# A change to a kernel

A Trainium2 kernel in raw Bass. Each change is traced through the code before it is run; then its result is given, and at the end why.

## The inputs

From the reference program:

~~~python
kernel_name = 'mk_adj_resnorm_d2_adj_r2_5c8205'
~~~

The reference program's inputs, by name, type and shape:

~~~text
x: float32 [2048, 256]
adj: int32 [2048, 2048]
nodemask: int32 [2048]
L0_gnn_h_target: float32 [2048, 256]
L0_gnn_ln1_scale: float32 [256]
L0_gnn_ln1_bias: float32 [256]
L0_gnn_Wq: float32 [256, 256]
L0_gnn_bq: float32 [256]
L0_gnn_Wk: float32 [256, 256]
L0_gnn_bk: float32 [256]
L0_gnn_Wv: float32 [256, 256]
L0_gnn_bv: float32 [256]
L0_gnn_Wo: float32 [256, 256]
L0_gnn_bo: float32 [256]
L0_gnn_ln2_scale: float32 [256]
L0_gnn_ln2_bias: float32 [256]
L0_gnn_W1: float32 [256, 1024]
L0_gnn_W2: float32 [1024, 256]
L1_gnn_W_w: float32 [256, 256]
L1_gnn_W_b: float32 [256]
L1_gnn_a: float32 [64, 1]
~~~

## The kernel

This version passes the check below. Parts that the changes do not touch are left out, as marked.

~~~python
import concourse.bass as bass
from concourse import mybir
from contextlib import ExitStack
P = 128
N = 2048
D = 256
H = 8
HD = D // H
NT = N // P
NC = D // P
FF = 4 * D
NF = FF // P
VW = HD + 1
PAIRS = NT // 2
NU = NT * NT
NV = NU + 6
NS = 2 * H
EPS = 1e-5
NEG = -1e30
EMPTY = -1e29
SLOPE = 0.2
AR = 4
def build(nc, ln1_sc, ln1_bc, bqc_d, Wbc, x, h_target, adj_s, nodemask, ln1_s, ln1_b, Wq, Wk, bk, Wv, bv, Wo, bo,
          ln2_s, ln2_b, W1, W2, Ww, WwT, Wb, att_a, out):
    f32, bf16, i32 = mybir.dt.float32, mybir.dt.bfloat16, mybir.dt.int32
    ALU, ACT, AX = mybir.AluOpType, mybir.ActivationFunctionType, mybir.AxisListType
    ds = bass.ds
    with ExitStack() as ctx:
        def sb(name, shape, dt=f32):
            return ctx.enter_context(nc.sbuf_tensor(name, shape, dt))
        def pb(name, shape):
            return ctx.enter_context(nc.psum_tensor(name, shape, f32))
        def sem(name):
            return ctx.enter_context(nc.semaphore(name))
        xs = sb("xs", [P, NT, D])
        ht = sb("ht", [P, NT, D])
        krows = sb("krows", [P, NT, D])
        vrows = sb("vrows", [P, NT, H * VW])
        qT = sb("qT", [P, NT, NC, P])
        macc = sb("macc", [P, NT, H])
        vmean = sb("vmean", [P, D])
        k_dram = [nc.dram_tensor(f"k_dram{l}", (N, D), f32).ap() for l in range(2)]
        v_dram = [nc.dram_tensor(f"v_dram{l}", (N, H * VW), f32).ap() for l in range(2)]
# ... lines 44 to 70 left out
        before = sb("before", [P, P], bf16)
        nhalf = sb("nhalf", [P, 2 * NT])
# ... lines 73 to 83 left out
        stats = sb("stats", [P, 4, 6])
        mv = sb("mv", [P, 2 * NT, 2])
        mv4 = sb("mv4", [P, 4, 2])
        ve = sb("ve", [P, 2 * NT])
        rstd = sb("rstd", [P, 2 * NT])
# ... lines 89 to 122 left out
        ctx = whole
        Oacc = sb("Oacc", [P, NT, H * VW])
        ctx = ExitStack()
        urow = [sb(f"urow{r}", [P, 2], i32) for r in range(2)]
# ... lines 127 to 134 left out
        Z = [sb(f"Z{r}", [P, H * P]) for r in range(2)]
        Y = sb("Y", [P, H * P])
        Pr = [sb(f"Pr{r}", [P, H * P]) for r in range(2)]
        PTs = [sb(f"PTs{r}", [P, H * P]) for r in range(2)]
        mu = sb("mu", [P, H])
        old = [sb(f"old{r}", [P, H]) for r in range(2)]
        dm = [sb(f"dm{r}", [P, H]) for r in range(2)]
        ea = [sb(f"ea{r}", [P, H]) for r in range(2)]
        ctx.close()
        ctx = ExitStack()
        e8 = sb("e8", [P, NT, H])
        w8 = sb("w8", [P, NT, H])
        l8 = sb("l8", [P, NT, H])
        ctxr = sb("ctxr", [P, 2, D])
        tmpr = sb("tmpr", [P, 2, D])
        z = sb("z", [P, 2, D])
        y = sb("y", [P, 2, D])
        yx = sb("yx", [P, 2, D])
        ctxT = sb("ctxT", [P, 2, NC, P])
        yT = sb("yT", [P, NC, 2, P])
        h1 = sb("h1", [P, NF, 2 * P])
        x1s = sb("x1s", [P, 2, D])
        x1T = sb("x1T", [P, 2, NC, P])
        qrow = sb("qrow", [P, 2, D])
        ctx.close()
        ctx = whole
# ... lines 161 to 166 left out
        adj_ld = [sem(f"adj_ld{r}") for r in range(AR)]
        adj_used, consts, dconsts, waug = sem("adj_used"), sem("consts"), sem("dconsts"), sem("waug")
        ve_ready, rstd_ready = sem("ve_ready"), sem("rstd_ready")
        xn_ready, xn_used, ht_done = sem("xn_ready"), sem("xn_used"), sem("ht_done")
        tx_ready, hT_ready, hT_used = sem("tx_ready"), sem("hT_ready"), sem("hT_used")
# ... lines 172 to 179 left out
        carrier = sem("carrier")
        out_done = sem("out_done")
        S = []
        for l in range(2):
            S.append({n: sem(f"{n}_{l}") for n in (
                "k_got0", "k_got1", "v_got0", "v_got1", "m_got0", "m_got1", "q_got0", "q_got1",
                "listed", "vlisted", "mask_ready", "kt_ready", "kt_done", "s_ready", "s_free",
                "y_ready", "z_ready", "exp_done", "ea_done", "pt_ready", "pt_done",
                "pv_done", "merged", "q_clear")})
        M = [{n: sem(f"{n}_m{l}") for n in (
            "w8_ready", "ctx_ready", "ctxT_ready", "ctxT_done", "wo_ready", "ve_ready",
            "rstd_ready", "y_ready", "yT_ready", "yT_done", "h1_ready", "h1_done", "ff_ready",
            "yx_ready", "x1_ready", "x1T_ready", "x1T_done", "h_ready", "h_done",
            "qrT_ready", "qT_done", "neg_ready", "exp_ready", "out_ready")} for l in range(2)]
        block = ctx.enter_context(nc.Block())
        def meet(e, k):
            e.drain().then_inc(phase, 1)
            e.wait_ge(phase, 5 * k)
        def load4(engine, table, p, top):
            return nc.values_load_multi_w_load_instructions(
                table[0:1, ds(p, 1), :].rearrange("o p f -> o (p f)"), engines=[engine], min_val=0,
                max_val=top)[1]
        def wait_alone(e, semaphore, value):
            e.wait_ge(semaphore, value)
            e.sem_inc(carrier, 1)
        def heads(ap, w):
            return ap.rearrange("p (h w) -> p h w", w=w)
        def values(ap):
            return heads(ap, VW)[:, :, 0:HD]
        def store_rows(g, l, j, n):
            g.dma_start(k_dram[l].rearrange("(p a) w -> p a w", a=NT)[:, ds(j, n), :],
                        krows[:, ds(j, n), :]).then_inc(kv_stored[l], 16)
            g.dma_start(v_dram[l].rearrange("(p a) w -> p a w", a=NT)[:, ds(j, n), :],
                        vrows[:, ds(j, n), :]).then_inc(kv_stored[l], 16)
        SMALL = 16 * 15
        def sync_attention(sp, l):
            s = S[l]
            np_ = sp.value_load(npair[0:1, 0:1], min_val=1, max_val=NU // 2)
            def bring(u, r, j):
                sp.wait_ge(s["s_ready"], u + 1)
                for a in range(4):
                    rows = slice(HD * a, HD * a + HD)
                    sp.dma_start(qz[r][rows, a:H:4, :],
                                 qT[rows, ds(j, 1), :, :].rearrange("p o c t -> p (o c) t")
                                 ).then_inc(s[f"q_got{r}"], 16)
            sp.wait_ge(s["q_clear"], 1)
            tiles = load4(mybir.EngineType.SP, tile4, 0, NT - 1)
            bring(0, 0, tiles[2])
            bring(1, 1, tiles[3])
            with sp.Fori(0, np_) as p:
                tiles = load4(mybir.EngineType.SP, tile4, p + 1, NT - 1)
                bring(p * 2 + 2, 0, tiles[2])
                bring(p * 2 + 3, 1, tiles[3])
            for r in range(2):
                wait_alone(sp, s[f"q_got{r}"], (np_ + 1) * 64)
        @block.sync
        def _(sp):
            sp.dma_start(xs[:, :, :], x.rearrange("(p a) d -> p a d", a=NT)).then_inc(ld_x, 16)
            sp.dma_start(ht[:, :, :], h_target.rearrange("(p a) d -> p a d", a=NT)).then_inc(ld_h, 16)
            adj_v = adj_s.rearrange("(p i j) a -> p i (j a)", i=NT, j=NT)
            for r in range(AR):
                sp.dma_start(adjb[r][:, :], adj_v[:, r, :]).then_inc(adj_ld[r], 16)
            with sp.Fori(1, NT // AR) as it:
                for r in range(AR):
                    sp.wait_ge(adj_used, it * AR + (r + 1 - AR))
                    sp.dma_start(adjb[r][:, :], adj_v[:, ds(it * AR + r, 1), :].rearrange(
                        "p i n -> p (i n)")).then_inc(adj_ld[r], 16)
            meet(sp, 1)
            sync_attention(sp, 0)
            meet(sp, 2)
            with sp.Fori(0, PAIRS) as i:
                sp.wait_ge(M[0]["h_done"], i * 2 + 2)
                store_rows(sp, 1, i * 2, 2)
            sp.wait_ge(kv_stored[1], 32 * PAIRS)
            meet(sp, 3)
            sync_attention(sp, 1)
            meet(sp, 4)
            sp.wait_ge(out_done, 16 * NT // 2)
        def pool_attention(g, l):
            s = S[l]
            np_ = g.value_load(npair[0:1, 0:1], min_val=1, max_val=NU // 2)
            def sources(u, r, c):
                wait_alone(g, s["mask_ready"], u + 1)
                wait_alone(g, s["kt_ready"], u + 1)
                g.tensor_copy(urow[r][:, 0:1], srow[:, ds(c, 1)])
                g.tensor_copy(uinv[r][:, :], invalid[:, ds(c, 1)])
                g.tensor_copy(urow[r][:, 1:2], mrow[:, ds(c, 1)]).then_inc(s["listed"], 1)
                wait_alone(g, s["listed"], u + 1)
                g.indirect_dma_start(Mg[r][:, :], None, adj_s,
                                     bass.IndirectOffsetOnAxis(ap=urow[r][:, 1:2], axis=0)
                                     ).then_inc(s[f"m_got{r}"], 16)
                g.indirect_dma_start(Kg[r][:, :], None, k_dram[l],
                                     bass.IndirectOffsetOnAxis(ap=urow[r][:, 0:1], axis=0)
                                     ).then_inc(s[f"k_got{r}"], 16)
            def gather_values(r):
                g.indirect_dma_start(Vg[r][:, :], None, v_dram[l],
                                     bass.IndirectOffsetOnAxis(ap=vrow[r][:, 0:1], axis=0)
                                     ).then_inc(s[f"v_got{r}"], 16)
            def source_values(u, r, c):
                wait_alone(g, s["pv_done"], u + 1)
                g.tensor_copy(vrow[r][:, 0:1], srow[:, ds(c, 1)]).then_inc(s["vlisted"], 1)
                wait_alone(g, s["vlisted"], u + 2)
                gather_values(r)
            for r in range(2):
                last = g.memset(qz[r][:, :, :], 0.0)
            last.then_inc(s["q_clear"], 1)
            g.memset(PTs[1][:, :], 0.0)
            g.memset(vrow[1][:, :], 0).then_inc(s["vlisted"], 1)
            wait_alone(g, s["vlisted"], 1)
            gather_values(1)
            first = g.value_load(npair[0:1, 3:4], min_val=0, max_val=NU)
            sources(0, 0, first)
            columns = load4(mybir.EngineType.Pool, col4, 0, NU)
            sources(1, 1, columns[0])
            source_values(0, 0, first)
            sources(2, 0, columns[1])
            third = g.value_load(npair[0:1, 1:2], min_val=0, max_val=NU)
            sources(3, 1, third)
            with g.Fori(0, np_) as p:
                columns = load4(mybir.EngineType.Pool, col4, p, NU)
                sources(p * 2 + 4, 0, columns[2])
                source_values(p * 2 + 1, 1, columns[0])
                sources(p * 2 + 5, 1, columns[3])
                source_values(p * 2 + 2, 0, columns[1])
            for n in ("m_got", "k_got"):
                for r in range(2):
                    wait_alone(g, s[f"{n}{r}"], (np_ + 2) * 16)
            for r in range(2):
                wait_alone(g, s[f"v_got{r}"], (np_ + 1) * 16)
        @block.gpsimd
        def _(g):
# ... lines 311 to 327 left out
            g.drain()
            g.affine_select(out=identf[:, :], in_=identf[:, :], compare_op=ALU.not_equal, fill=1.0,
                            base=0, pattern=[[-1, P]], channel_multiplier=1)
            g.affine_select(out=before[:, :], in_=before[:, :], compare_op=ALU.is_ge, fill=0.0,
                            base=-1, pattern=[[1, P]], channel_multiplier=-1)
            g.drain().then_inc(consts, 1)
            g.wait_ge(ve_ready, 1)
            g.tensor_tensor(rstd[:, :], ve[:, :], nhalf[:, :], ALU.pow).then_inc(rstd_ready, 1)
            g.wait_ge(ld_small, SMALL)
            g.drain().then_inc(ht_done, 2)
            g.tensor_tensor(bobc[:, :], bobc[:, :], b1bc[:, :], ALU.add)
            g.drain()
            with g.Fori(0, NT // AR) as it:
                for k in range(AR):
                    j = it * AR + k
                    row = ht[:, ds(j, 1), :].rearrange("p o d -> p (o d)")
                    g.wait_ge(xn_ready, j + 1)
                    g.tensor_tensor(row, xn[k % 2][:, 1, :], s1bc[:, :], ALU.mult)
                    g.drain().then_inc(ht_done, 1)
                    g.tensor_tensor(row, row, bobc[:, :], ALU.add)
                wait_alone(g, kv_done, it * AR + (AR + 2))
                store_rows(g, 0, it * AR, AR)
            g.wait_ge(kv_stored[0], 32 * NT // AR)
            meet(g, 1)
            pool_attention(g, 0)
            meet(g, 2)
            g.memset(krows[:, :, :], 0.0)
            g.memset(qrow[:, :, :], 0.0)
            g.drain()
            g.memset(krows[:, :, 0:D:HD], 1.0)
            g.memset(qrow[:, :, 1:D:HD], 1.0)
            g.drain().then_inc(consts, 1)
            m = M[0]
            def average(i):
                for k in range(2):
                    mine = Oacc[:, ds(i * 2 + k, 1), :].rearrange("p o w -> p (o w)")
                    g.tensor_tensor(heads(ctxr[:, k, :], HD), values(mine),
                                    w8[:, ds(i * 2 + k, 1), :].rearrange("p o h -> p (o h)")
                                    .unsqueeze(2).broadcast_to([P, H, HD]), ALU.mult)
                    g.tensor_tensor(heads(tmpr[:, k, :], HD), heads(vmean[:, :], HD),
                                    e8[:, ds(i * 2 + k, 1), :].rearrange("p o h -> p (o h)")
                                    .unsqueeze(2).broadcast_to([P, H, HD]), ALU.mult)
                g.drain()
                g.tensor_tensor(ctxr[:, :, :], ctxr[:, :, :], tmpr[:, :, :], ALU.add
                                ).then_inc(m["ctx_ready"], 1)
            def rsqrt(count):
                g.wait_ge(m["ve_ready"], count)
                g.tensor_tensor(rstd[:, 0:2], ve[:, 0:2], nhalf[:, 0:2], ALU.pow
                                ).then_inc(m["rstd_ready"], 1)
            def residual(i):
                g.wait_ge(m["y_ready"], i + 1)
                g.tensor_tensor(yx[:, :, :], y[:, :, :], xs[:, ds(i * 2, 2), :], ALU.add
                                ).then_inc(m["yx_ready"], 1)
            g.wait_ge(m["w8_ready"], 1)
            average(0)
            rsqrt(1)
            average(1)
            residual(0)
            rsqrt(2)
            with g.Fori(1, PAIRS - 1) as i:
                rsqrt(i * 2 + 1)
                average(i + 1)
                residual(i)
                rsqrt(i * 2 + 2)
            rsqrt(PAIRS * 2 - 1)
            residual(PAIRS - 1)
            rsqrt(PAIRS * 2)
            meet(g, 3)
            pool_attention(g, 1)
            meet(g, 4)
            m = M[1]
            with g.Fori(0, NT // 2) as it:
                g.wait_ge(m["ve_ready"], it + 1)
                g.tensor_tensor(rstd[:, 0:2], ve[:, 0:2], nhalf[:, 0:2], ALU.pow
                                ).then_inc(m["rstd_ready"], 1)
                wait_alone(g, m["out_ready"], it + 1)
                g.dma_start(out.rearrange("(p a) d -> p a d", a=NT)[:, ds(it * 2, 2), :],
                            ht[:, ds(it * 2, 2), :]).then_inc(out_done, 16)
        def bcast(ap):
            return ap.partition_broadcast(P)
        def act_attention(act, l):
            s = S[l]
            np_ = act.value_load(npair[0:1, 0:1], min_val=1, max_val=NU // 2)
            act.drain().then_inc(s["kt_done"], 1)
            act.drain().then_inc(s["exp_done"], 2)
            act.drain().then_inc(s["ea_done"], 1)
            act.drain().then_inc(s["pt_done"], 1)
            act.preload_act_table(ACT.Exp)
            def keys(u, r):
                act.wait_ge(s["kt_ready"], u + 3)
                act.wait_ge(s["s_ready"], u + 1)
                act.activation(KTs[r][:, :], pKT[:, 0:D], ACT.Copy).then_inc(s["kt_done"], 1)
            def slope(u, r):
                act.wait_ge(s["s_ready"], u + 3)
                act.wait_ge(s["s_free"], u + 2)
                act.activation(Y[:, :], pS[r][:, :], ACT.Copy, scale=SLOPE).then_inc(s["y_ready"], 1)
            def weights(u, r):
                act.wait_ge(s["z_ready"], u + 3)
                act.wait_ge(s["pt_ready"], u + 1)
                act.activation(Pr[r][:, :], Z[r][:, :], ACT.Exp).then_inc(s["exp_done"], 1)
                act.activation(ea[r][:, :], dm[r][:, :], ACT.Exp).then_inc(s["ea_done"], 1)
            def transposed(u, r):
                act.wait_ge(s["pt_ready"], u + 3)
                act.wait_ge(s["pv_done"], u + 1)
                act.activation(PTs[r][:, :], pPT[:, :], ACT.Copy).then_inc(s["pt_done"], 1)
            keys(0, 0)
            keys(1, 1)
            if l == 1:
                slope(0, 0)
                slope(1, 1)
            keys(2, 0)
            with act.Fori(0, np_) as p:
                for r in range(2):
                    u = p * 2 + r
                    weights(u, r)
                    if l == 1:
                        slope(u + 2, r)
                    transposed(u, r)
                    keys(u + 3, 1 - r)
        @block.scalar
        def _(act):
            def small(dst, src):
                act.dma_start(dst, src).then_inc(ld_small, 16)
            for c in range(NC):
                rows = slice(P * c, P * c + P)
# ... lines 453 to 479 left out
            with act.Fori(0, NT // 2) as it:
                def scale(j, r):
                    act.wait_ge(tx_ready, j + 1)
                    act.wait_ge(hT_used, j + 1)
                    for i in range(2):
                        for c in range(NC):
                            last = act.activation(
                                hT[r][:, i, c, :], pS[r][:, (2 * i + c) * P:(2 * i + c + 1) * P],
                                ACT.Identity, bias=b1c[:, c:c + 1], scale=s1c[:, c:c + 1])
                    last.then_inc(hT_ready, 1)
                def queries(j, r):
                    act.wait_ge(qp_ready, j + 1)
                    for c in range(NC):
                        last = act.activation(
                            qT[:, ds(j, 1), c, :].rearrange("p o t -> p (o t)"),
                            (pKT, pO)[r][:, c * P:(c + 1) * P],
                            ACT.Identity, bias=bqc[:, c:c + 1], scale=float(HD) ** -0.5)
                    last.then_inc(q_done, 1)
# ... lines 498 to 505 left out
            act.preload_act_table(ACT.Gelu_apprx_tanh)
            def turned(i, src, dst, ready, done):
                act.wait_ge(m[ready], i + 1)
                act.activation(dst, src, ACT.Copy).then_inc(m[done], 1)
            def turned_ctx(i):
                turned(i, pS[0][:, 0:512], ctxT[:, :, :, :].rearrange("p k c t -> p (k c t)"),
                       "ctxT_ready", "ctxT_done")
            def turned_y(i):
                turned(i, pS[1][:, 0:512], yT[:, :, :, :].rearrange("p c k t -> p (c k t)"),
                       "yT_ready", "yT_done")
            def turned_x1(i):
                act.wait_ge(m["x1_ready"], i + 1)
                act.activation(xs[:, ds(i * 2, 2), :], x1s[:, :, :], ACT.Copy)
                turned(i, pKT[:, :], x1T[:, :, :, :].rearrange("p k c t -> p (k c t)"),
                       "x1T_ready", "x1T_done")
            def turned_q(i):
                turned(i, pKT[:, :], qT[:, ds(i * 2, 2), :, :].rearrange("p k c t -> p (k c t)"),
                       "qrT_ready", "qT_done")
            def gelu(i):
                for f in range(NF // 2):
                    act.wait_ge(m["h1_ready"], i * (NF // 2) + (f + 1))
                    act.activation(h1[:, 2 * f:2 * f + 2, :].rearrange("p f t -> p (f t)"),
                                   (pS[1][:, 512:1024], pPT[:, 0:512])[f % 2],
                                   ACT.Gelu_apprx_tanh).then_inc(m["h1_done"], 1)
            act.drain().then_inc(m["qT_done"], 1)
            turned_ctx(0)
            turned_y(0)
            gelu(0)
            turned_ctx(1)
            turned_y(1)
            with act.Fori(1, PAIRS - 1) as i:
                gelu(i)
                turned_x1(i - 1)
                turned_ctx(i + 1)
                turned_y(i + 1)
                turned_q(i - 1)
            gelu(PAIRS - 1)
            turned_x1(PAIRS - 2)
            turned_q(PAIRS - 2)
            turned_x1(PAIRS - 1)
            turned_q(PAIRS - 1)
            meet(act, 3)
            act_attention(act, 1)
            meet(act, 4)
            m = M[1]
            with act.Fori(0, NT // 2) as it:
                act.wait_ge(m["neg_ready"], it + 1)
                act.activation(tmpr[:, :, :], tmpr[:, :, :], ACT.Exp).then_inc(m["exp_ready"], 1)
        def vector_attention(v, l):
            s = S[l]
            np_ = v.value_load(npair[0:1, 0:1], min_val=1, max_val=NU // 2)
            v.memset(macc[:, :, :], NEG)
            v.memset(Oacc[:, :, :], 0.0)
            for r in range(2):
                v.memset(ea[r][:, :], 1.0)
            v.memset(pO[:, 0:H * VW], 0.0)
            v.drain().then_inc(s["mask_ready"], 2)
            v.drain().then_inc(s["s_free"], 2)
            v.drain().then_inc(s["z_ready"], 2)
            def per_tile(a, j):
                return a[:, ds(j, 1), :].rearrange("p o w -> p (o w)")
            def mask(u, r, half):
                v.wait_ge(s[f"m_got{r}"], half * 16 + 16)
                v.wait_ge(s["s_ready"], u + 1)
                v.tensor_scalar(Mb[r][:, :], Mg[r][:, :], 0.0, uinv[r][:, 0:1], ALU.is_equal, ALU.max
                                ).then_inc(s["mask_ready"], 1)
            def leak(u, r):
                v.wait_ge(s["y_ready"], u + 1)
                v.wait_ge(s["exp_done"], u + 1)
                v.tensor_tensor(Z[r][:, :], pS[r][:, :], Y[:, :], ALU.max).then_inc(s["s_free"], 1)
            def add(u, j):
                mine = per_tile(Oacc, j)
                v.wait_ge(s["pv_done"], u + 3)
                v.tensor_tensor(mine, mine, pO[:, 0:H * VW], ALU.add).then_inc(s["merged"], 1)
            def rescale(u, r, j):
                mine = per_tile(Oacc, j)
                v.wait_ge(s["ea_done"], u + 2)
                v.tensor_tensor(heads(mine, VW), heads(mine, VW),
                                ea[r][:, :].unsqueeze(2).broadcast_to([P, H, VW]), ALU.mult)
            def step(u, r, tiles):
# ... lines 586 to 596 left out
                v.tensor_tensor(heads(Z[r][:, :], P), heads(scores[:, :], P),
                                kept.unsqueeze(2).broadcast_to([P, H, P]), ALU.subtract
                                ).then_inc(s["z_ready"], 1)
                add(u - 2, tiles[0])
# ... lines 601 to 604 left out
            if l == 1:
                leak(0, 0)
            with v.Fori(0, np_) as p:
                tiles = load4(mybir.EngineType.DVE, tile4, p, NT - 1)
                for r in range(2):
# ... lines 610 to 615 left out
                v.drain()
                add(np_ * 2 + (r - 2), tiles[r])
        def averaging_weights(v, ready):
            sums = Oacc[:, :, :].rearrange("p j (h w) -> p j h w", w=VW)[:, :, :, HD]
            v.tensor_scalar(e8[:, :, :], macc[:, :, :], EMPTY, None, ALU.is_lt)
            v.drain()
            v.tensor_tensor(l8[:, :, :], e8[:, :, :], sums, ALU.add)
            v.tensor_scalar(w8[:, :, :], e8[:, :, :], -1.0, 1.0, ALU.mult, ALU.add)
            v.drain()
            v.reciprocal(l8[:, :, :], l8[:, :, :])
            v.drain()
            v.tensor_tensor(w8[:, :, :], w8[:, :, :], l8[:, :, :], ALU.mult).then_inc(ready, 1)
        def averages(v, j0, dst):
            for k in range(2):
                j = ds(j0 + k, 1)
                v.tensor_tensor(heads(dst[:, k, :], HD),
                                values(Oacc[:, j, :].rearrange("p o w -> p (o w)")),
                                w8[:, j, :].rearrange("p o h -> p (o h)").unsqueeze(2)
                                .broadcast_to([P, H, HD]), ALU.mult)
                v.tensor_tensor(heads(tmpr[:, k, :], HD), heads(vmean[:, :], HD),
                                e8[:, j, :].rearrange("p o h -> p (o h)").unsqueeze(2)
                                .broadcast_to([P, H, HD]), ALU.mult)
            v.drain()
            v.tensor_tensor(dst[:, :, :], dst[:, :, :], tmpr[:, :, :], ALU.add)
            v.drain()
        def statistics(v, rows, ready):
            v.drain()
            for k in range(2):
                v.bn_stats(stats[:, k, :], rows[:, k, :])
            v.drain()
            for k in range(2):
                v.bn_aggr(mv[:, k, :], stats[:, k, :])
            v.drain()
            v.tensor_scalar(ve[:, 0:2], mv[:, 0:2, 1], EPS, None, ALU.add).then_inc(ready, 1)
        def between(v):
            m = M[0]
            def norm2(i, count):
                v.wait_ge(m["wo_ready"], i + 1)
                v.tensor_tensor(z[:, :, :], pS[0][:, 512:1024].rearrange("p (k d) -> p k d", k=2),
                                ht[:, ds(i * 2, 2), :], ALU.add)
                statistics(v, z, m["ve_ready"])
                v.wait_ge(m["rstd_ready"], count)
                for k in range(2):
                    v.tensor_scalar(y[:, k, :], z[:, k, :], mv[:, k, 0:1], rstd[:, k:k + 1],
                                    ALU.subtract, ALU.mult)
                v.drain()
                for k in range(2):
                    v.scalar_tensor_tensor(y[:, k, :], y[:, k, :], tm[:, ds(i * 2 + k, 1)],
                                           s2bc[:, :], ALU.mult, ALU.mult)
                v.drain()
                for k in range(2):
                    v.scalar_tensor_tensor(y[:, k, :], b2bc[:, :], tm[:, ds(i * 2 + k, 1)],
                                           y[:, k, :], ALU.mult, ALU.add)
                v.drain().then_inc(m["y_ready"], 1)
            def norm3(i, count):
                v.wait_ge(m["yx_ready"], i + 1)
                v.wait_ge(m["ff_ready"], i + 1)
                v.tensor_tensor(z[:, :, :], pPT[:, 512:1024].rearrange("p (k d) -> p k d", k=2),
                                yx[:, :, :], ALU.add)
                statistics(v, z, m["ve_ready"])
                v.wait_ge(m["rstd_ready"], count)
                for k in range(2):
                    v.tensor_scalar(x1s[:, k, :], z[:, k, :], mv[:, k, 0:1], rstd[:, k:k + 1],
                                    ALU.subtract, ALU.mult)
                v.drain().then_inc(m["x1_ready"], 1)
            def values_scores(i):
                for k in range(2):
                    v.wait_ge(m["h_ready"], i * 2 + (k + 1))
                    j, h = i * 2 + k, (pO, pS[1])[k]
                    v.tensor_tensor(values(vrows[:, ds(j, 1), :].rearrange("p o d -> p (o d)")),
                                    heads(h[:, 0:D], HD), heads(bh[:, 0:D], HD), ALU.add)
                    v.tensor_tensor(qrow[:, k, 0:D:HD], h[:, D:D + H], bh[:, D:D + H], ALU.add)
                    v.tensor_tensor(krows[:, ds(j, 1), 1:D:HD].rearrange("p o h -> p (o h)"),
                                    h[:, D + H:D + NS], bh[:, D + H:D + NS], ALU.add)
                    v.drain().then_inc(m["h_done"], 1)
            averaging_weights(v, m["w8_ready"])
            v.wait_ge(ld_late, 16 * 7)
            v.wait_ge(consts, 2)
            norm2(0, 1)
            norm2(1, 2)
            with v.Fori(1, PAIRS - 1) as i:
                norm3(i - 1, i * 2 + 1)
                values_scores(i - 1)
                norm2(i + 1, i * 2 + 2)
            norm3(PAIRS - 2, PAIRS * 2 - 1)
            values_scores(PAIRS - 2)
            norm3(PAIRS - 1, PAIRS * 2)
            values_scores(PAIRS - 1)
            v.wait_ge(vm_ready, 2)
            v.tensor_copy(vmean[:, :], pS[0][:, 0:D])
        def ending(v):
            m = M[1]
            averaging_weights(v, m["w8_ready"])
            v.drain()
            with v.Fori(0, NT // 2) as it:
                j0 = it * 2
                averages(v, j0, ctxr)
                v.tensor_scalar(tmpr[:, :, :], ctxr[:, :, :], 0.0, None, ALU.min
                                ).then_inc(m["neg_ready"], 1)
                v.scalar_tensor_tensor(y[:, :, :].rearrange("p k d -> p (k d)"),
                                       ctxr[:, :, :].rearrange("p k d -> p (k d)"), 0.0,
                                       xs[:, ds(j0, 2), :].rearrange("p k d -> p (k d)"),
                                       ALU.max, ALU.add)
                v.drain()
                v.wait_ge(m["exp_ready"], it + 1)
                v.scalar_tensor_tensor(y[:, :, :].rearrange("p k d -> p (k d)"),
                                       tmpr[:, :, :].rearrange("p k d -> p (k d)"), -1.0,
                                       y[:, :, :].rearrange("p k d -> p (k d)"), ALU.add, ALU.add)
                statistics(v, y, m["ve_ready"])
                v.wait_ge(m["rstd_ready"], it + 1)
                for k in range(2):
                    v.tensor_scalar(ht[:, ds(j0 + k, 1), :].rearrange("p o d -> p (o d)"), y[:, k, :],
                                    mv[:, k, 0:1], rstd[:, k:k + 1], ALU.subtract, ALU.mult)
                v.drain().then_inc(m["out_ready"], 1)
        @block.vector
        def _(v):
            v.wait_ge(ld_x, 16)
            v.wait_ge(ld_h, 16)
            with v.Fori(0, NT // 2) as it:
                for k in range(2):
                    for i, src in enumerate((xs, ht)):
                        v.bn_stats(stats[:, 2 * k + i, :],
                                   src[:, ds(it * 2 + k, 1), :].rearrange("p o d -> p (o d)"))
                v.drain()
                for k in range(4):
                    v.bn_aggr(mv4[:, k, :], stats[:, k, :])
                v.drain()
                v.tensor_copy(mv[:, ds(it * 4, 4), :], mv4[:, :, :])
            v.drain()
            v.tensor_scalar(ve[:, :], mv[:, :, 1], EPS, None, ALU.add).then_inc(ve_ready, 1)
            v.wait_ge(ld_small, SMALL)
            v.tensor_scalar(tm[:, :], nmi[:, :], 1.0, None, ALU.is_equal)
            v.tensor_scalar(bqc[:, :], bqc[:, :], float(HD) ** -0.5, None, ALU.mult)
            v.wait_ge(consts, 1)
            v.tensor_copy(identb[:, :], identf[:, :])
            v.tensor_scalar(negi[:, :, :], identf[:, :].unsqueeze(1).broadcast_to([P, 4, P]), NEG,
                            None, ALU.mult)
            for c in range(NC):
                for q in range(4):
                    rows = slice(HD * q, HD * q + HD)
                    for i in range(2):
                        h = i * H + 4 * c + q
                        v.tensor_copy(ablk[rows, c, h:h + 1], acol[rows, i:i + 1])
            v.tensor_copy(bhm[:, :, :], bhc[:, :].unsqueeze(2).broadcast_to([P, NC, P]))
            v.drain().then_inc(dconsts, 1)
            v.drain().then_inc(kv_done, 2)
            v.wait_ge(rstd_ready, 1)
            with v.Fori(0, NT // AR) as it:
                def normalise(j, r):
                    v.wait_ge(xn_used, j + 1)
                    v.wait_ge(ht_done, j + 1)
                    for i, src in enumerate((xs, ht)):
                        last = v.tensor_scalar(
                            xn[r][:, i, :], src[:, ds(j, 1), :].rearrange("p o d -> p (o d)"),
                            mv[:, ds(j * 2 + i, 1), 0:1].rearrange("p o d -> p (o d)"),
                            rstd[:, ds(j * 2 + i, 1)], ALU.subtract, ALU.mult)
                    last.then_inc(xn_ready, 1)
                def edges(j, k):
                    v.wait_ge(adj_ld[k], it * 16 + 16)
                    v.tensor_reduce(anyf[:, ds(j * NT, NT)],
                                    adjb[k][:, :].rearrange("p (j a) -> p j a", a=P), AX.X, ALU.max,
                                    apply_absolute_value=True).then_inc(adj_used, 1)
                def keys_values(j, r):
                    v.wait_ge(kvp_ready, j + 1)
                    kvp = pPT[:, 512 * r:512 * r + 512]
                    v.scalar_tensor_tensor(krows[:, ds(j, 1), :].rearrange("p o d -> p (o d)"),
                                           kvp[:, 0:D], tm[:, ds(j, 1)], bkv[:, 0:D],
                                           ALU.mult, ALU.add)
                    v.scalar_tensor_tensor(values(vrows[:, ds(j, 1), :].rearrange("p o d -> p (o d)")),
                                           heads(kvp[:, D:2 * D], HD), tm[:, ds(j, 1)],
                                           heads(bkv[:, D:2 * D], HD),
                                           ALU.mult, ALU.add).then_inc(kv_done, 1)
                for half in range(AR // 2):
                    pair = [(it * AR + (2 * half + r), r) for r in range(2)]
# ... lines 790 to 795 left out
            v.drain()
            v.tensor_scalar(any16[:, :], anyf[:, :], 0.0, None, ALU.is_gt).then_inc(any_ready, 1)
            v.wait_ge(pos_ready, 1)
            v.scalar_tensor_tensor(place[:, :], pS[0][:, 512:512 + NU], 1.0, any16[:, :],
# ... lines 800 to 897 left out
        def mean_values(pe):
            for j in range(NT):
                last = pe.matmul(heads(pS[0][:, 0:D], HD), onesm[:, :], values(vrows[:, j, :]),
                                 start=(j == 0), stop=(j == NT - 1))
            last.then_inc(vm_ready, 1)
# ... lines 903 to 909 left out
            def turn_keys(u, r, half):
                pe.wait_ge(s[f"k_got{r}"], half * 16 + 16)
                pe.wait_ge(s["kt_done"], u + 1)
                for c in range(NC):
                    last = pe.transpose(pKT[:, c * P:(c + 1) * P], Kg[r][:, c * P:(c + 1) * P],
                                        identf[:, :])
                last.then_inc(s["kt_ready"], 1)
# ... lines 917 to 930 left out
            def turn_weights(u, r):
                pe.wait_ge(s["exp_done"], u + 3)
                pe.wait_ge(s["pt_done"], u + 1)
                for h in range(H):
                    last = pe.transpose(pPT[:, h * P:(h + 1) * P], Pr[r][:, h * P:(h + 1) * P],
                                        identf[:, :])
                last.then_inc(s["pt_ready"], 1)
            def weigh(u, r, half):
                pe.wait_ge(s["pt_done"], u + 2)
                pe.wait_ge(s[f"v_got{r}"], half * 16 + 16)
                pe.wait_ge(s["merged"], u + 2)
                for h in range(H):
                    last = pe.matmul(pO[:, h * VW:(h + 1) * VW], PTs[r][:, h * P:(h + 1) * P],
                                     Vg[r][:, h * VW:(h + 1) * VW], start=True, stop=True)
                last.then_inc(s["pv_done"], 1)
# ... lines 946 to 958 left out
        def dense(pe):
            m = M[0]
            def turn(dst, rows, order, ready):
                for b, (k, c) in enumerate(order):
                    last = pe.transpose(dst[:, b * P:(b + 1) * P], rows[:, k, c * P:(c + 1) * P],
                                        identf[:, :])
                last.then_inc(ready, 1)
            by_tile = [(k, c) for k in range(2) for c in range(NC)]
            by_chunk = [(k, c) for c in range(NC) for k in range(2)]
            def project_out(i):
                pe.wait_ge(m["ctx_ready"], i + 1)
                turn(pS[0], ctxr, by_tile, m["ctxT_ready"])
                pe.wait_ge(m["ctxT_done"], i + 1)
                for k in range(2):
                    for c in range(NC):
                        last = pe.matmul(pS[0][:, 512 + D * k:512 + D * (k + 1)], ctxT[:, k, c, :],
                                         wo[:, c, :], start=(c == 0), stop=(c == NC - 1))
                last.then_inc(m["wo_ready"], 1)
            def turn_y(i):
                pe.wait_ge(m["y_ready"], i + 1)
                turn(pS[1], y, by_chunk, m["yT_ready"])
            def widen(i):
                pe.wait_ge(m["yT_done"], i + 1)
                for f in range(NF):
                    if f % 2 == 0 and f >= 4:
                        pe.wait_ge(m["h1_done"], i * (NF // 2) + (f // 2 - 1))
                    bank = (pS[1][:, 512:1024], pPT[:, 0:512])[(f // 2) % 2]
                    for c in range(NC):
                        last = pe.matmul(bank[:, (f % 2) * 2 * P:(f % 2 + 1) * 2 * P],
                                         w1[:, c, f * P:(f + 1) * P],
                                         yT[:, c, :, :].rearrange("p k t -> p (k t)"),
                                         start=(c == 0), stop=(c == NC - 1))
                    if f % 2:
                        last.then_inc(m["h1_ready"], 1)
            def narrow(i):
                pe.wait_ge(m["h1_done"], i * (NF // 2) + NF // 2)
                for k in range(2):
                    for f in range(NF):
                        last = pe.matmul(pPT[:, 512 + D * k:512 + D * (k + 1)],
                                         h1[:, f, k * P:(k + 1) * P], w2[:, f, :],
                                         start=(f == 0), stop=(f == NF - 1))
                last.then_inc(m["ff_ready"], 1)
            def project_values(i):
                pe.wait_ge(m["x1_ready"], i + 1)
                pe.wait_ge(m["qT_done"], i + 1)
                turn(pKT, x1s, by_tile, m["x1T_ready"])
                pe.wait_ge(m["x1T_done"], i + 1)
                for k in range(2):
                    for c in range(NC):
                        last = pe.matmul((pO, pS[1])[k][:, 0:D + NS], x1T[:, k, c, :], wwT[:, c, :],
                                         start=(c == 0), stop=(c == NC - 1))
                    last.then_inc(m["h_ready"], 1)
            def turn_queries(i):
                pe.wait_ge(m["h_done"], i * 2 + 2)
                turn(pKT, qrow, by_tile, m["qrT_ready"])
            project_out(0)
            turn_y(0)
            widen(0)
            project_out(1)
            narrow(0)
            turn_y(1)
            with pe.Fori(1, PAIRS - 1) as i:
                widen(i)
                project_values(i - 1)
                project_out(i + 1)
                narrow(i)
                pe.wait_ge(m["h_done"], i * 2)
                turn_y(i + 1)
                turn_queries(i - 1)
            widen(PAIRS - 1)
            project_values(PAIRS - 2)
            narrow(PAIRS - 1)
            turn_queries(PAIRS - 2)
            project_values(PAIRS - 1)
            turn_queries(PAIRS - 1)
            pe.wait_ge(m["qT_done"], PAIRS + 1)
            mean_values(pe)
        @block.tensor
        def _(pe):
            pe.drain().then_inc(xn_used, 2)
            pe.drain().then_inc(hT_used, 2)
            pe.wait_ge(consts, 1)
            pe.wait_ge(ld_w, 16 * 6)
            with pe.Fori(0, NT // 2) as it:
                def turn(j, r):
                    pe.wait_ge(xn_ready, j + 1)
                    pe.wait_ge(hT_ready, j + 1)
                    for i in range(2):
                        for c in range(NC):
                            last = pe.transpose(pS[r][:, (2 * i + c) * P:(2 * i + c + 1) * P],
                                                xn[r][:, i, c * P:(c + 1) * P], identf[:, :])
                    last.then_inc(tx_ready, 1)
                    pe.drain().then_inc(xn_used, 1)
# ... lines 1052 to 1118 left out
def kernel(x, adj, nodemask, L0_gnn_h_target, L0_gnn_ln1_scale, L0_gnn_ln1_bias, L0_gnn_Wq,
# ... lines 1120 to 1125 left out
    def by_chunk(a, width):
        return np.asarray(a).reshape(-1, width).T
# ... lines 1128 to 1139 left out
    args = {k: nc.dram_tensor(f"in_{k}", a.shape, mybir.dt.from_np(a.dtype),
                              kind="ExternalInput").ap() for k, a in host.items()}
    args["out"] = nc.dram_tensor("out_0", (N, D), mybir.dt.float32, kind="ExternalOutput").ap()
# ... lines 1143 to 1146 left out
~~~

## The check

Each version is built for the chip and then run in the instruction-level simulator with its race detector on. The run must end, and the outputs must be finite and agree with the reference within bounds. A version can fail by a data race, a semaphore race, a deadlock, NaN or inf, wrong values, a read of memory that it has not written, or a refusal by the build. The simulator fills memory that was never written with NaN and refuses most reads of bytes that still belong to an earlier tile.

## Change 1, to the kernel above

~~~diff
--- before.py
+++ after.py
@@ -145,6 +145,8 @@
         e8 = sb("e8", [P, NT, H])
         w8 = sb("w8", [P, NT, H])
         l8 = sb("l8", [P, NT, H])
+        negmean = sb("negmean", [P, NT])
+        shift = sb("shift", [P, NT])
         ctxr = sb("ctxr", [P, 2, D])
         tmpr = sb("tmpr", [P, 2, D])
         z = sb("z", [P, 2, D])
@@ -190,7 +192,7 @@
             "w8_ready", "ctx_ready", "ctxT_ready", "ctxT_done", "wo_ready", "ve_ready",
             "rstd_ready", "y_ready", "yT_ready", "yT_done", "h1_ready", "h1_done", "ff_ready",
             "yx_ready", "x1_ready", "x1T_ready", "x1T_done", "h_ready", "h_done",
-            "qrT_ready", "qT_done", "neg_ready", "exp_ready", "out_ready")} for l in range(2)]
+            "qrT_ready", "qT_done", "mean_ready", "c_ready", "relu_done", "exp_ready", "out_ready")} for l in range(2)]
         block = ctx.enter_context(nc.Block())
         def meet(e, k):
             e.drain().then_inc(phase, 1)
@@ -211,6 +213,8 @@
                         krows[:, ds(j, n), :]).then_inc(kv_stored[l], 16)
             g.dma_start(v_dram[l].rearrange("(p a) w -> p a w", a=NT)[:, ds(j, n), :],
                         vrows[:, ds(j, n), :]).then_inc(kv_stored[l], 16)
+        def mean_part(j):
+            return qT[:, ds(j, 1), :, :].rearrange("p o c t -> p (o c t)")
         SMALL = 16 * 15
         def sync_attention(sp, l):
             s = S[l]
@@ -254,7 +258,11 @@
             meet(sp, 3)
             sync_attention(sp, 1)
             meet(sp, 4)
-            sp.wait_ge(out_done, 16 * NT // 2)
+            with sp.Fori(0, PAIRS) as i:
+                sp.wait_ge(M[1]["out_ready"], i + 1)
+                sp.dma_start(out.rearrange("(p a) d -> p a d", a=NT)[:, ds(i * 2, 2), :],
+                             krows[:, ds(i * 2, 2), :]).then_inc(out_done, 16)
+            sp.wait_ge(out_done, 16 * PAIRS)
         def pool_attention(g, l):
             s = S[l]
             np_ = g.value_load(npair[0:1, 0:1], min_val=1, max_val=NU // 2)
@@ -351,12 +359,6 @@
             meet(g, 1)
             pool_attention(g, 0)
             meet(g, 2)
-            g.memset(krows[:, :, :], 0.0)
-            g.memset(qrow[:, :, :], 0.0)
-            g.drain()
-            g.memset(krows[:, :, 0:D:HD], 1.0)
-            g.memset(qrow[:, :, 1:D:HD], 1.0)
-            g.drain().then_inc(consts, 1)
             m = M[0]
             def average(i):
                 for k in range(2):
@@ -380,8 +382,15 @@
                                 ).then_inc(m["yx_ready"], 1)
             g.wait_ge(m["w8_ready"], 1)
             average(0)
+            g.wait_ge(m["ctxT_ready"], 1)
+            average(1)
+            g.memset(qrow[:, :, :], 0.0)
+            g.drain()
+            g.memset(qrow[:, :, 1:D:HD], 1.0)
             rsqrt(1)
-            average(1)
+            g.memset(krows[:, :, :], 0.0)
+            g.drain()
+            g.memset(krows[:, :, 0:D:HD], 1.0).then_inc(consts, 1)
             residual(0)
             rsqrt(2)
             with g.Fori(1, PAIRS - 1) as i:
@@ -396,13 +405,20 @@
             pool_attention(g, 1)
             meet(g, 4)
             m = M[1]
-            with g.Fori(0, NT // 2) as it:
-                g.wait_ge(m["ve_ready"], it + 1)
-                g.tensor_tensor(rstd[:, 0:2], ve[:, 0:2], nhalf[:, 0:2], ALU.pow
+            g.wait_ge(m["w8_ready"], 1)
+            with g.Fori(0, PAIRS) as i:
+                for k in range(2):
+                    last = g.tensor_tensor(heads(mean_part(i * 2 + k), HD), heads(vmean[:, :], HD),
+                                           e8[:, ds(i * 2 + k, 1), :].rearrange("p o h -> p (o h)")
+                                           .unsqueeze(2).broadcast_to([P, H, HD]), ALU.mult)
+                last.then_inc(m["mean_ready"], 1)
+            with g.Fori(0, PAIRS) as i:
+                pair = ds(i * 2, 2)
+                wait_alone(g, m["ve_ready"], i + 1)
+                g.tensor_tensor(rstd[:, pair], ve[:, pair], nhalf[:, 0:2], ALU.pow)
+                g.drain()
+                g.tensor_tensor(shift[:, pair], negmean[:, pair], rstd[:, pair], ALU.mult
                                 ).then_inc(m["rstd_ready"], 1)
-                wait_alone(g, m["out_ready"], it + 1)
-                g.dma_start(out.rearrange("(p a) d -> p a d", a=NT)[:, ds(it * 2, 2), :],
-                            ht[:, ds(it * 2, 2), :]).then_inc(out_done, 16)
         def bcast(ap):
             return ap.partition_broadcast(P)
         def act_attention(act, l):
@@ -529,9 +545,9 @@
                                    ACT.Gelu_apprx_tanh).then_inc(m["h1_done"], 1)
             act.drain().then_inc(m["qT_done"], 1)
             turned_ctx(0)
+            turned_ctx(1)
             turned_y(0)
             gelu(0)
-            turned_ctx(1)
             turned_y(1)
             with act.Fori(1, PAIRS - 1) as i:
                 gelu(i)
@@ -548,9 +564,25 @@
             act_attention(act, 1)
             meet(act, 4)
             m = M[1]
-            with act.Fori(0, NT // 2) as it:
-                act.wait_ge(m["neg_ready"], it + 1)
-                act.activation(tmpr[:, :, :], tmpr[:, :, :], ACT.Exp).then_inc(m["exp_ready"], 1)
+            def exponentials(i):
+                e = vrows[:, ds(i * 2, 2), 0:D]
+                wait_alone(act, m["c_ready"], i + 1)
+                act.activation(e, krows[:, ds(i * 2, 2), :], ACT.Relu, scale=-1.0
+                               ).then_inc(m["relu_done"], 1)
+                wait_alone(act, m["relu_done"], i + 1)
+                act.activation(e, e, ACT.Exp, scale=-1.0).then_inc(m["exp_ready"], 1)
+            def normalised(i):
+                wait_alone(act, m["rstd_ready"], i + 1)
+                for k in range(2):
+                    j = i * 2 + k
+                    last = act.activation(krows[:, ds(j, 1), :], ht[:, ds(j, 1), :], ACT.Identity,
+                                          bias=shift[:, ds(j, 1)], scale=rstd[:, ds(j, 1)])
+                last.then_inc(m["out_ready"], 1)
+            exponentials(0)
+            with act.Fori(0, PAIRS - 1) as i:
+                exponentials(i + 1)
+                normalised(i)
+            normalised(PAIRS - 1)
         def vector_attention(v, l):
             s = S[l]
             np_ = v.value_load(npair[0:1, 0:1], min_val=1, max_val=NU // 2)
@@ -625,19 +657,6 @@
             v.reciprocal(l8[:, :, :], l8[:, :, :])
             v.drain()
             v.tensor_tensor(w8[:, :, :], w8[:, :, :], l8[:, :, :], ALU.mult).then_inc(ready, 1)
-        def averages(v, j0, dst):
-            for k in range(2):
-                j = ds(j0 + k, 1)
-                v.tensor_tensor(heads(dst[:, k, :], HD),
-                                values(Oacc[:, j, :].rearrange("p o w -> p (o w)")),
-                                w8[:, j, :].rearrange("p o h -> p (o h)").unsqueeze(2)
-                                .broadcast_to([P, H, HD]), ALU.mult)
-                v.tensor_tensor(heads(tmpr[:, k, :], HD), heads(vmean[:, :], HD),
-                                e8[:, j, :].rearrange("p o h -> p (o h)").unsqueeze(2)
-                                .broadcast_to([P, H, HD]), ALU.mult)
-            v.drain()
-            v.tensor_tensor(dst[:, :, :], dst[:, :, :], tmpr[:, :, :], ALU.add)
-            v.drain()
         def statistics(v, rows, ready):
             v.drain()
             for k in range(2):
@@ -690,9 +709,10 @@
                     v.drain().then_inc(m["h_done"], 1)
             averaging_weights(v, m["w8_ready"])
             v.wait_ge(ld_late, 16 * 7)
+            norm2(0, 1)
+            v.wait_ge(m["yT_ready"], 1)
+            norm2(1, 2)
             v.wait_ge(consts, 2)
-            norm2(0, 1)
-            norm2(1, 2)
             with v.Fori(1, PAIRS - 1) as i:
                 norm3(i - 1, i * 2 + 1)
                 values_scores(i - 1)
@@ -705,28 +725,61 @@
             v.tensor_copy(vmean[:, :], pS[0][:, 0:D])
         def ending(v):
             m = M[1]
+            def average(i):
+                for k in range(2):
+                    j = ds(i * 2 + k, 1)
+                    v.tensor_tensor(heads(krows[:, j, :].rearrange("p o d -> p (o d)"), HD),
+                                    values(Oacc[:, j, :].rearrange("p o w -> p (o w)")),
+                                    w8[:, j, :].rearrange("p o h -> p (o h)").unsqueeze(2)
+                                    .broadcast_to([P, H, HD]), ALU.mult)
+            def fill(i):
+                pair = krows[:, ds(i * 2, 2), :].rearrange("p k d -> p (k d)")
+                v.wait_ge(m["mean_ready"], i + 1)
+                v.tensor_tensor(pair, pair, qT[:, ds(i * 2, 2), :, :].rearrange("p k c t -> p (k c t)"),
+                                ALU.add).then_inc(m["c_ready"], 1)
+            def positive(i):
+                v.scalar_tensor_tensor(ht[:, ds(i * 2, 2), :], krows[:, ds(i * 2, 2), :], 0.0,
+                                       xs[:, ds(i * 2, 2), :], ALU.max, ALU.add)
+            def negative(i):
+                v.wait_ge(m["exp_ready"], i + 1)
+                v.scalar_tensor_tensor(ht[:, ds(i * 2, 2), :], vrows[:, ds(i * 2, 2), 0:D], -1.0,
+                                       ht[:, ds(i * 2, 2), :], ALU.add, ALU.add)
+            def moments(i):
+                for k in range(2):
+                    v.bn_stats(stats[:, k, :], ht[:, ds(i * 2 + k, 1), :].rearrange("p o d -> p (o d)"))
+            def gather_moments():
+                for k in range(2):
+                    v.bn_aggr(mv[:, k, :], stats[:, k, :])
+            def hand_over(i):
+                v.tensor_scalar(negmean[:, ds(i * 2, 2)], mv[:, 0:2, 0], -1.0, None, ALU.mult)
+                v.tensor_scalar(ve[:, ds(i * 2, 2)], mv[:, 0:2, 1], EPS, None, ALU.add
+                                ).then_inc(m["ve_ready"], 1)
             averaging_weights(v, m["w8_ready"])
             v.drain()
-            with v.Fori(0, NT // 2) as it:
-                j0 = it * 2
-                averages(v, j0, ctxr)
-                v.tensor_scalar(tmpr[:, :, :], ctxr[:, :, :], 0.0, None, ALU.min
-                                ).then_inc(m["neg_ready"], 1)
-                v.scalar_tensor_tensor(y[:, :, :].rearrange("p k d -> p (k d)"),
-                                       ctxr[:, :, :].rearrange("p k d -> p (k d)"), 0.0,
-                                       xs[:, ds(j0, 2), :].rearrange("p k d -> p (k d)"),
-                                       ALU.max, ALU.add)
+            average(0)
+            v.drain()
+            fill(0)
+            v.drain()
+            positive(0)
+            v.drain()
+            with v.Fori(0, PAIRS - 1) as i:
+                average(i + 1)
+                negative(i)
                 v.drain()
-                v.wait_ge(m["exp_ready"], it + 1)
-                v.scalar_tensor_tensor(y[:, :, :].rearrange("p k d -> p (k d)"),
-                                       tmpr[:, :, :].rearrange("p k d -> p (k d)"), -1.0,
-                                       y[:, :, :].rearrange("p k d -> p (k d)"), ALU.add, ALU.add)
-                statistics(v, y, m["ve_ready"])
-                v.wait_ge(m["rstd_ready"], it + 1)
-                for k in range(2):
-                    v.tensor_scalar(ht[:, ds(j0 + k, 1), :].rearrange("p o d -> p (o d)"), y[:, k, :],
-                                    mv[:, k, 0:1], rstd[:, k:k + 1], ALU.subtract, ALU.mult)
-                v.drain().then_inc(m["out_ready"], 1)
+                fill(i + 1)
+                moments(i)
+                v.drain()
+                positive(i + 1)
+                gather_moments()
+                v.drain()
+                hand_over(i)
+            negative(PAIRS - 1)
+            v.drain()
+            moments(PAIRS - 1)
+            v.drain()
+            gather_moments()
+            v.drain()
+            hand_over(PAIRS - 1)
         @block.vector
         def _(v):
             v.wait_ge(ld_x, 16)
@@ -1012,9 +1065,10 @@
                 pe.wait_ge(m["h_done"], i * 2 + 2)
                 turn(pKT, qrow, by_tile, m["qrT_ready"])
             project_out(0)
+            pe.wait_ge(m["ve_ready"], 1)
+            project_out(1)
             turn_y(0)
             widen(0)
-            project_out(1)
             narrow(0)
             turn_y(1)
             with pe.Fori(1, PAIRS - 1) as i:
~~~

### Trace

1. The diff, hunk by hunk.
- Two tiles `negmean`, `shift`, `[P, NT]` f32, 64 bytes a partition each, join the second scratch stack (the one with `e8`, `w8`, `ctxr`).
- Semaphore `neg_ready` is replaced by `mean_ready`, `c_ready`, `relu_done`: two more per layer, four in all.
- `mean_part(j)` is a view of `qT`.
- SP issues the output stores from `krows`, pair by pair, on `out_ready`.
- Pool, middle phase: the memsets of `krows` and `qrow` move after `average(0)`, `average(1)`, `rsqrt(1)`; a wait on `ctxT_ready` >= 1 comes in.
- Pool, ending: mean parts into `qT`, then pow and `shift`.
- ACT, middle: `turned_ctx(1)` moves before `turned_y(0)`. ACT, ending: Relu, Exp, Identity.
- DVE: `averages` goes; `between` reorders and waits on `yT_ready`; `ending` is pipelined.
- PE: waits `ve_ready` >= 1, then `project_out(1)` before `turn_y(0)`.

2. Semaphore count. The old S dictionaries hold 24 names and M 24, twice each: 96. The new M has 26, so 100. Individual ones are perhaps 50. That stays below the 256 on the core, of which some are reserved. Space grows by 128 bytes a partition, in a stack that may not be the taller: the attention stack has Z, Y, Pr, PTs at 4 KiB each, seven tiles, plus gathers. The mlp stack has ten 2 KiB tiles (ctxr, tmpr, z, y, yx, ctxT, yT, x1s, x1T, qrow: 20 KiB), h1 8 KiB and 1.5 KiB, so about 29.5 KiB. Attention has at least 28 KiB plus Kg, Vg, Mg, Mb, qz. Hence attention is taller, and the growth costs nothing.

3. Middle phase, Pool `average(1)`. It writes `ctxr`, which PE transposes read in `project_out(0)`. The new `g.wait_ge(m["ctxT_ready"], 1)` orders those reads, as the increment is attached to the last transpose and MATMULs complete in program order. It rewrites `tmpr`, last read by Pool's own add in `average(0)`. That add was not drained, but Pool cores each own their partitions, and the add increments `ctx_ready`; PE waits `ctx_ready` >= 1 before the transposes, whose completion Pool now waits for. Ordered transitively.

4. `average(1)` increments `ctx_ready` to 2. PE: `project_out(0)` (wo_ready 1), waits `ve_ready` >= 1, then `project_out(1)`. Can transposes into `pS[0][:, 0:512]` overwrite before ACT reads? `project_out(0)` waits `ctxT_done` >= 1 itself. `project_out(1)` then waits `ctxT_done` >= 2 and writes `pS[0][:, 512:1024]`, which DVE's `norm2(0)` reads in its z add. `ve_ready` >= 1 is incremented by a later DVE instruction after a drain in `statistics`, so the read is complete. ACT writes `ctxT` in `turned_ctx(1)` while PE matmuls of `project_out(0)` may still read it? `turned_ctx(1)` waits `ctxT_ready` >= 2, incremented by PE transposes after those matmuls. Ordered.

5. Is `wo_ready` 2 read ambiguous? DVE `norm2(0)` waits 1, `norm2(1)` waits 2. PE increments are one engine's in order. Bank `pS[0]` upper after `project_out(1)` is held until DVE `norm2(1)` reads it. The next writer is `project_out(2)` in the loop at i=1. Before it, PE does `widen(0)`, `narrow(0)`, `turn_y(1)` with `y_ready` >= 2, which follows `norm2(1)`. Ordered.

6. DVE `norm2(1)` overwrites `y`, read by `turn_y(0)` and by Pool `residual(0)`. The new `v.wait_ge(m["yT_ready"], 1)` covers PE. Pool's `residual(0)` reads `y` into `yx` after `y_ready` >= 1. In `norm2(1)`, `y` is written after `rstd_ready` >= 2, and Pool's `rsqrt(2)` stands after `residual(0)`. Is that increment proof of completion of `residual(0)` on every core? The instruction completes when all eight cores are done; each core runs in order, so rsqrt(2) complete means residual(0) is complete too. The `z` tile: `norm2(1)` writes `z` with `norm2(0)` reads drained. `ve` written in `statistics` of `norm2(1)` after Pool's `rsqrt(1)`: `norm2(0)` waited `rstd_ready` >= 1. `rstd` rewritten by `rsqrt(2)` after `ve_ready` 2, past drains.

7. Deadlock of the middle prologue. Pool: w8, average(0), ctxT_ready 1 (PE project_out(0), needs ctx 1), average(1), qrow memsets, rsqrt(1) on ve_ready 1 (DVE norm2(0) needs wo 1, `ld_late`), krows memset, residual(0) on y_ready 1, rsqrt(2) on ve_ready 2. DVE for norm2(1) needs yT_ready 1 and wo 2. PE: ve 1, project_out(1) needs ctx 2 and ctxT_done 2, which ACT gives second; then turn_y(0) on y 1; widen(0) needs yT_done 1 from ACT `turned_y(0)`. ACT order ctx, ctx, y, gelu matches. PE `narrow(0)` then `turn_y(1)` on y 2. No cycle.

8. Loop i=1. PE `widen(1)` writes `pS[1]` upper and `pPT` lower, as before, and `h1` is rewritten by ACT after `h1_ready`. Gelu(1)'s first output overwrites `h1` read by narrow(0); PE order of `h1_ready` after narrow(0) covers it. ACT loop i=1: gelu(1), turned_x1(0), turned_ctx(2). Pool loop i=1: rsqrt(3), average(2), residual(1). `average(2)` rewrites `ctxr`, read by PE `project_out(1)`. `rsqrt(3)` waits `ve_ready` 3 from `norm3(0)`, which follows `norm2(1)`, wo 2. Ordered.

9. `qrow` and `krows` memsets. The second memset of `qrow` has no drain before it beyond the one given between the two; the final `krows` memset carries `consts`. Is `qrow`'s last memset complete when `consts` reaches 2? Later instructions on the same cores follow it, and a `g.drain()` lies between. DVE waits `consts` >= 2 before the loop where `values_scores` writes both. `krows` was gathered to DRAM before `meet`. Does `qrow` alias attention tiles? The meet fences that. `consts` before was 1; other waiters of 2 printed are only DVE's.

10. `krows[:, :, 0:D:HD]` = 1.0 after a zero memset, unchanged in content. `store_rows(sp, 1, ...)` on `h_done` 2i+2: DVE waited `consts` first, so SP sees the memset transitively.

11. Ending, what `qT`, `krows`, `vrows` still serve. After `meet(4)`: `qT` was read by SP's `bring` DMAs, waited with `wait_alone(sp, s["q_got{r}"], (np_+1)*64)` before meet 4. `krows` and `vrows` were stored with `kv_stored[1]` waited at `32 * PAIRS` before meet 3, and `mean_values` reads ended before `vm_ready` 2 and meet 3. All three are free.

12. DVE and aliasing: `negmean`, `shift`, `e8`, `w8`, `l8` live in the scratch that attention used; all the ending's writes to them come after meet 4.

13. Pool mean parts: waits `w8_ready` >= 1; does that prove `e8` complete? `e8` was followed by `v.drain()`. `vmean` is written in `between` before meet 3. Shapes: `mean_part` merges `[P,1,2,128]` to 256, then `heads` 8x32. Sixteen ops, `mean_ready` 1 to 8. DVE `fill(i)` waits i+1: first 1, middle 4, last 8. Pool's per-instruction last increment covers the k=0 op by per-core order.

14. DVE `average(0)`: `w8` drained. Writes `krows` pair 0; drain; `fill(0)` in place add; `c_ready` 1 attached to that add. Drain; `positive(0)` reads `krows` and `xs`, writes `ht` pair 0. `ht` last read in `between` on DVE. `xs` last written by ACT in `turned_x1`, before meet.

15. ACT `exponentials(i)`: waits `c_ready` i+1, reads `krows` pair i, writes `vrows[.., 0:D]`, Relu(-c), then own-engine wait on `relu_done`, then Exp(-relu) in place. exp(-max(-c,0)) = exp(min(c,0)). Correct. A strided `[P,2,256]` view against `[P,2,256]` matches. Full-shape 3D operands are passed to ACT already (`tmpr[:, :, :]`).

16. `negative(i)` waits `exp_ready` i+1, adds e - 1 + ht. Its ht is written by `positive(i)`, separated by drain (loop: `positive(i+1)`, `gather_moments`, drain, `hand_over`, then next trip's `average`, `negative(i+1)`). Then ELU + x: max(c,0)+x + exp(min(c,0)) - 1. Right.

17. Loop trip i=0: average(1), negative(0), drain, fill(1), moments(0) reads `ht` pair 0, writes `stats`; drain; positive(1) reads krows pair 1; gather_moments reads `stats`, writes `mv`; drain; hand_over(0) reads `mv`. Trip 1: average(2), negative(1), drain, fill, `moments(1)` writes `stats` past drains; `gather_moments` writes `mv`, hand_over(0)'s reads behind drains. Trip 6 ends at pair 7 filled; the tail does negative(7), moments, aggr, hand_over(7). `ve_ready` totals 8.

18. Is `negmean` complete at `ve_ready`? `hand_over` writes `negmean` with no increment, then `ve` with one, back to back on DVE. Pool reads both after `ve_ready`. The Trainium skill says DVE is strict FIFO and that the next op does not start until the pipe empties unless not held, but also that the DRAIN is no data-visibility fence on the same engine. Does completion of the second imply the first? Queue order with in-order completion suggests so; the same idiom is printed in the passing code: `last.then_inc(xn_ready, 1)` covers two `tensor_scalar`s read by PE. The semaphore of a later in-order instruction is the ordinary signal, so the question leans to safe.

19. Pool: `rstd[:, pair]` with `ve[:, pair]`, pow, drain, then `shift = negmean * rstd` with `rstd_ready`. `ve`/`rstd` are 2*NT wide, pair up to 14..15. nhalf[:, 0:2] is -0.5. Separate columns per pair, so no WAR. `rstd` complete under `rstd_ready` by the drain. Offsets match `ds(j, 1)` in ACT.

20. ACT `normalised(i)`: krows pair i = ht*rstd + shift. WAR on `krows` pair i: read by DVE `positive(i)`; `ve_ready` i+1 comes later on DVE past drains, and `rstd_ready` follows. Read by ACT Relu: own-engine wait on `relu_done`. RAW on `ht`: `negative(i)` drained before. Read of `ht` by DVE `moments`: a read. `krows[:, ds(j,1), :]` is 3D `[P,1,256]`, matching in shapes; bias `[P,1]`. Fine.

21. ACT order: exp(0); trip i: exp(i+1), norm(i). exp(i+1) needs c_ready i+2, given in DVE trip i by fill(i+1), before hand_over(i). DVE negative(i) needs exp_ready i+1, issued by ACT before normalised(i). No cycle. `wait_alone` increments `carrier` from several engines, never waited in printed lines.

22. SP: waits `out_ready` i+1, stores `krows` pair; `then_inc` sits on the last of two activations, the k=0 one complete in ACT FIFO order. `out_done` 16*8 = 128, same total. Old Pool store is gone, so only SP increments. Loop DMAs in flight share `out_done`, but the only wait is for the full total. Same engine pipeline reuse: `krows` pair is never rewritten.

23. Exp of ACT with Relu and Identity: Exp is preloaded in `act_attention`; relu, copy and identity are in every set as filler. Precision unaffected.

24. PE ordering: `pe.wait_ge(m["ve_ready"], 1)`, a semaphore incremented only by DVE, read at 1 by PE and Pool. Could a DVE update be unordered with it? Waits are `>=` on a monotone counter. `yT_ready` by DVE likewise, `ctxT_ready` by Pool likewise.

25. Weighing. No step left a fault. The riskiest new accesses are `project_out(1)` overwriting `pS[0][:, 512:1024]`, closed by `pe.wait_ge(m["ve_ready"], 1)`, and `norm2(1)` overwriting `y`, closed by the `yT_ready` wait together with `rsqrt(2)` standing behind `residual(0)`. The residual doubt is `negmean` published by its neighbour's increment in step 18. The forecast is that the version will pass.

Verdict before the run: it passes the check (chance of passing: 80 in 100).

### Result

The version passed the check.

## Why change 1 passed

A near version failed with a data race:

~~~text
RaceCondition: Single-core race (core 0)
READ(ht) without proper synchronization with prior op WRITE(ht) which is DVE instruction #1305, but this READ is only synchronized with DVE instructions through #1304.
Prior Instruction I-3273 : DVE TensorScalarPtr out=[dt.float32@ht_set:[[4096, 128], [1, 512]]] in=[dt.float32@krows_set:[[4096, 128], [1, 512]], 0, dt.float32@xs_set:[[4096, 128], [1, 512]]] op0=AluOpType.max reverse0=False op1=AluOpType.add reverse1=False apply_transpose=False is_tensor_scalar_addr=False is_scalar_tensor_tensor=True is_tensor_tensor_scan=False negate_second_output=False 
[cut]
~~~

From that version to this one:

~~~diff
--- before.py
+++ after.py
@@ -762,4 +762,5 @@
             v.drain()
             positive(0)
+            v.drain()
             with v.Fori(0, PAIRS - 1) as i:
                 average(i + 1)
~~~

The tightest place is the entry to the DVE loop in `ending`. `positive(0)` writes pair 0 of `ht`, and the first trip runs `average(1)` and then `negative(0)`, which reads and rewrites that pair. Its wait, `v.wait_ge(m["exp_ready"], i + 1)`, does not cover the write: `exp_ready` follows `c_ready`, which `fill(0)` raises before `positive(0)` is issued. Only the `v.drain()` between `positive(0)` and the loop orders the two.

The near version lacks exactly that line. Its message names a DVE `max` then `add` over `krows` and `xs` as the unsynchronised write of `ht`, instruction #1305, with the read covered only through #1304. That form is `positive`. Inside the loop, `positive(i + 1)` is followed by a drain after `gather_moments()`, so the write is `positive(0)`. The reader is likely `negative(0)`; the message does not print it.

The deciding rule comes from the message: DVE issue order alone does not synchronise a read with an earlier DVE write. The skill's Vector page agrees that a same-engine read-after-write is unsafe. It also measured on trn2 that one intervening DVE op removed the staleness in its cases. Here the two multiplies of `average(1)` intervene, so harm on a chip from the near version is doubtful and not run.

The trace in hindsight. The forecast was right. Step 16 decided it, with "separated by drain", but its bracket walks only the loop's drains. Step 14 stops at `positive(0)`, and step 25 ranks other accesses as riskiest, so the drain before the loop was never singled out. Step 1 is inexact: it puts the memsets of both `krows` and `qrow` after `rsqrt(1)`, but in the diff the `qrow` memsets stand before it, as step 7 has them. The slip did not touch the verdict.

Step 18 left a doubt about `negmean` published by the next instruction's increment. The pass settles it for the checker only. Step 2 rested partly on left-out tile sizes, and step 21 on `carrier` having no wait in the printed lines.

To carry over. When a DVE loop is software-pipelined, check the hand-over from the prologue into the first trip separately: each prologue write that the first trip reads needs a drain or wait between it and that read. A drain that comes after the read in the loop body covers only later trips.
